# A change to a kernel

A Trainium2 kernel in raw Bass. Each change is traced through the code before it is run; then its result is given, and at the end why.

## The inputs

The reference program's inputs, by name, type and shape:

~~~text
L0_attn_hidden_states: float32 [2, 1024, 256]
L0_attn_Wq: float32 [2048, 256]
L0_attn_Wk: float32 [512, 256]
L0_attn_Wv: float32 [512, 256]
L0_attn_Wo: float32 [256, 2048]
L0_ffn_gate_w: float32 [64, 256]
L0_ffn_w_gate_up: float32 [64, 352, 256]
L0_ffn_w_down: float32 [64, 256, 176]
L0_ffn_ws_gate_up: float32 [704, 256]
L0_ffn_ws_down: float32 [256, 352]
~~~

## The kernel

This version passes the check below. Parts that the changes do not touch are left out, as marked.

~~~python
from contextlib import ExitStack
import numpy as np
import concourse.bass as bass
from concourse import mybir
F32 = mybir.dt.float32
F32R = mybir.dt.float32r
BF16 = mybir.dt.bfloat16
I32 = mybir.dt.int32
U32 = mybir.dt.uint32
ALU = mybir.AluOpType
ACT = mybir.ActivationFunctionType
AX = mybir.AxisListType
P = 128
B, S, H = 2, 1024, 256
T = B * S
HK = H // P
NH, NKV, HD = 16, 4, 128
GROUP = NH // NKV
HALF = S // 2
TILES = T // P
BT = S // P
WCOLS = (GROUP + 2) * HD
# ... lines 23 to 37 stand in the diff
MASKED = -1.0e30
KV_ROUND = 2
ROUNDS = B * NKV // KV_ROUND
# ... lines 41 to 83 left out
def attention(nc, dram, resid, consts):
    with ExitStack() as ctx:
        def sb(name, shape, dt=F32):
            return ctx.enter_context(nc.sbuf_tensor(name, shape, dt))
        def sem(name):
            return ctx.enter_context(nc.semaphore(name))
# ... lines 90 to 92 left out
        x_hi, x_lo = sb("x_hi", [P, HK, S], F32R), sb("x_lo", [P, HK, S], F32R)
# ... lines 94 to 101 left out
        turned = pair_of("turned", [P, HALF], F32)
# ... lines 103 to 106 left out
        empty = sb("empty", [P, ROW])
# ... lines 108 to 110 left out
        pt_ps = [ctx.enter_context(nc.psum_tensor(f"pt{i}", [P, 512], F32)) for i in range(2)]
        o_ps = ctx.enter_context(nc.psum_tensor("o_ps", [P, 512], F32))
        proj_ps = ctx.enter_context(nc.psum_tensor("proj_ps", [P, 512], F32))
        tables_in, resid_in = sem("tables_in"), sem("resid_in")
        x_in, w_in, wo_in, empty_out = sem("x_in"), sem("w_in"), sem("wo_in"), sem("empty_out")
        consts_made, const_step = sem("consts_made"), sem("const_step")
        x_hi_made, x_split = sem("x_hi_made"), sem("x_split")
# ... lines 118 to 142 left out
        def _(sp):
            sp.dma_start(cos[:], dram["cos"]).then_inc(tables_in, 16)
            sp.dma_start(sin[:], dram["sin"]).then_inc(tables_in, 16)
            def body(k, first, last):
# ... lines 147 to 150 left out
                for n in range(FIRST, FIRST + STEPS):
                    i = at(SPLIT_X, n)
                    if runs(i, SPLITS, first, last):
                        sp.wait_ge(x_split, now(k, SPLITS, i))
                        sp.dma_start(x_raw[:], dram["xT"][bass.ds(batch_of(k + i // SPLITS), 1), i % 2]
                                     .rearrange("o p k t -> (o p) k t")).then_inc(x_in, 16)
# ... lines 157 to 165 left out
                                     .rearrange("o p h c -> (o p) h c")).then_inc(wo_in, 16)
                    if first and n == FIRST + STEPS - 1:
                        sp.dma_start(resid[:], dram["x"].rearrange("(i p) c -> p i c", p=P)).then_inc(resid_in, 16)
# ... lines 169 to 175 stand in the diff
            sp.wait_ge(resid_in, 16)
        @block.gpsimd
        def _(pool):
            pool.sem_inc(x_split, SPLITS)
            pool.sem_inc(w_split, SPLITS)
            pool.sem_inc(wo_split, SPLITS)
            for s in (sin_made, turn_made, turn_split):
                pool.sem_inc(s, len(ROPES))
            pool.memset(ident[:], 0.0).then_inc(const_step, 1)
            pool.memset(causal[:], 0.0).then_inc(const_step, 1)
            pool.memset(empty[:], 0.0).then_inc(const_step, 1)
# ... lines 187 to 368 left out
        def _(pe):
# ... lines 370 to 381 left out
            def body(k, first, last):
# ... lines 383 to 428 left out
                for n in range(FIRST, FIRST + STEPS):
# ... lines 430 to 456 left out
                    if runs(j, PAIRS, first, last):
# ... lines 458 to 463 left out
                        for t in (range(count // 2) if n % 2 == 0 else range(count // 2, count)):
                            q0 = P if t == count - 1 else 0
                            qs = slice(q0, 2 * P)
                            mm = products(o_ps[:, qs], (v_hi[u][:, t, :], v_lo[u][:, t, :]),
                                          (pt_hi[j % 2][:, t, qs], pt_lo[j % 2][:, t, qs]), t == 0, t == count - 1)
                        if n % 2 == 1:
                            mm.then_inc(o_summed, 1)
                    use = fill_at(n)
# ... lines 472 to 477 stand in the diff
            return ctx.enter_context(nc.sbuf_tensor(name, shape, dt))
        def sem(name):
            return ctx.enter_context(nc.semaphore(name))
# ... lines 481 to 487 stand in the diff
        top_id = sb("top_id", [P, TILES, 8])
        shifted, exp_all = sb("shifted", [P, TILES, E]), sb("exp_all", [P, TILES, E])
        exp_top = sb("exp_top", [P, TILES, TOPK])
# ... lines 491 to 494 left out
        before, ones = sb("before", [P, P], BF16), sb("ones", [P, P], BF16)
        counts, counts_int = sb("counts", [P, E]), sb("counts_int", [P, E], I32)
        blocks, blocks_to, first_row = sb("blocks", [P, E]), sb("blocks_to", [P, E]), sb("first_row", [P, E])
        one_row = sb("one_row", [P, E])
        slot_of = sb("slot_of", [P, TILES, E])
# ... lines 500 to 513 stand in the diff
        moments_made, deviation_made, normed = sem("moments_made"), sem("deviation_made"), sem("normed")
        xt_turned, xt_made, logits_made = sem("xt_turned"), sem("xt_made"), sem("logits_made")
# ... lines 516 to 541 stand in the diff
            pool.memset(ones[:], 1.0).then_inc(const_step, 1)
            pool.memset(one_row[:], 1.0).then_inc(const_step, 1)
            pool.memset(goes_with[:], 1.0).then_inc(const_step, 1)
# ... lines 545 to 551 left out
            pool.iota(goes_with[:, :, :, 0], [[P, TILES], [T, WAYS]], base=0, channel_multiplier=1,
                      allow_small_or_imprecise_dtypes=True).then_inc(const_step, 1)
# ... lines 554 to 586 stand in the diff
            def then(ins):
                steps[0] += 1
                ins.then_inc(dve_step, 1)
                dve.wait_ge(dve_step, steps[0])
# ... lines 591 to 596 left out
            dve.tensor_scalar(deviation[:], moments[:, :, 1], EPS_LN, None, ALU.add).then_inc(moments_made, 1)
            dve.wait_ge(deviation_made, 1)
# ... lines 599 to 611 left out
            dve.tensor_tensor(exp_top[:], top[:, :, 0:TOPK], top[:, :, 0:1].broadcast_to([P, TILES, TOPK]),
                              ALU.subtract).then_inc(shifted_made, 1)
            dve.wait_ge(shifted_made, 1)
# ... lines 615 to 623 left out
            dve.sem_inc(mask_made, 1)
            dve.wait_ge(places_made, 1)
            then(dve.tensor_scalar(counts[:], counts_ps[:, 0:E], float(BLK - 1), None, ALU.add))
# ... lines 627 to 633 stand in the diff
            then(dve.tensor_tensor(slot_of[:], places_ps[:].rearrange("p (i e) -> p i e", e=E),
                                   first_row[:].unsqueeze(1).broadcast_to([P, TILES, E]), ALU.add))
# ... lines 636 to 638 left out
            dve.tensor_copy(slots_int[:], slots[:]).then_inc(slots_made, 1)
            dve.wait_ge(exps_made, 2)
            dve.tensor_reduce(sum_all[:], exp_all[:], AX.X, ALU.add)
            then(dve.tensor_reduce(sum_top[:], exp_top[:], AX.X, ALU.add))
            then(dve.scalar_tensor_tensor(out=sum_top[:], in0=sum_all[:], scalar=EPS_TOPK, in1=sum_top[:],
                                          op0=ALU.mult, op1=ALU.add))
# ... lines 645 to 665 stand in the diff
                    pe.wait_ge(xt_made, i - 1)
                for k in range(HK):
                    mm = nc.tensor.transpose(xt_ps[i % 2][:, k * P:(k + 1) * P], resid[:, i, k * P:(k + 1) * P], ident[:])
                mm.then_inc(xt_turned, 1)
            turn(0)
            for i in range(TILES):
                if i + 1 < TILES:
# ... lines 673 to 679 stand in the diff
            pe.wait_ge(consts_set, 1)
            picks = mask[:, (TOPK - 1) % 2]
            for i in range(TILES):
                mm = nc.tensor.matmul(counts_ps[:, 0:E], ones[:], picks[:, i, :], start=(i == 0), stop=(i == TILES - 1))
            mm.then_inc(places_made, 1)
            for i in range(TILES):
                out = places_ps[:, i * E:(i + 1) * E]
                mm = nc.tensor.matmul(out, before[:], picks[:, i, :], start=True, stop=(i == 0))
# ... lines 688 to 724 stand in the diff
        parts_in = [sem(f"parts_in{i}") for i in range(RING)]
        parts_used, dve_step = sem("parts_used"), sem("dve_step2")
        variance_made, deviation_made, normed, out_done = sem("variance_made"), sem("deviation_made"), sem("normed2"), sem("out_done")
        block = ctx.enter_context(nc.Block())
# ... lines 729 to 772 stand in the diff
                    pool.indirect_dma_start(
# ... lines 774 to 914 stand in the diff
    angle = np.concatenate([angle, angle], axis=-1).T
    sin = np.sin(angle) * HD ** -0.25
# ... lines 917 to 920 left out
        resid = ctx.enter_context(nc.sbuf_tensor("resid", [P, TILES, H], F32))
        consts = {"ident": ctx.enter_context(nc.sbuf_tensor("ident", [P, P], F32)),
                  "table": ctx.enter_context(nc.sbuf_tensor("table", [1, P + 1], I32))}
# ... lines 924 to 926 left out
def kernel(**inputs):
    import concourse.bacc as bacc
    from concourse.bass_utils import run_bass_kernel_spmd
    def given(name):
        return np.asarray(inputs[f"L0_{name}"])
    x = given("attn_hidden_states").reshape(T, H)
    cos, sin = rope_tables()
    qkv = np.concatenate([given("attn_Wq").reshape(NKV, GROUP * HD, H), given("attn_Wk").reshape(NKV, HD, H),
                          given("attn_Wv").reshape(NKV, HD, H)], axis=1)
    shared_up = given("ffn_ws_gate_up").reshape(2, SHARED, FFN, H).transpose(1, 0, 2, 3).reshape(SHARED, 2 * FFN, H)
# ... lines 937 to 944 stand in the diff
        "cos": cos, "sin": sin,
# ... lines 946 to 952 stand in the diff
    nc = bacc.Bacc("TRN2", target_bir_lowering=False, num_devices=1)
    dram = {k[3:]: nc.dram_tensor(k, v.shape, F32, kind="ExternalInput").ap() for k, v in arrays.items()}
# ... lines 955 to 961 stand in the diff
    return got.results[0]["out"]
~~~

## The check

Each version is built for the chip and then run in the instruction-level simulator with its race detector on. The run must end, and the outputs must be finite and agree with the reference within bounds. A version can fail by a data race, a semaphore race, a deadlock, NaN or inf, wrong values, a read of memory that it has not written, or a refusal by the build. The simulator fills memory that was never written with NaN and refuses most reads of bytes that still belong to an earlier tile.

## Change 1, to the kernel above

~~~diff
--- before.py
+++ after.py
@@ -23,15 +23,17 @@
 EPS_LN = 1e-5
 E, TOPK, FFN = 64, 6, 176
 SHARED = 2
-WAYS = TOPK + SHARED
+WAYS = TOPK
 TAIL = FFN - P
 UP_AT = 64
 GCOLS = 2 * P + UP_AT + TAIL
 BLK = 256
 SUB = BLK // P
-SHARED_BLOCKS = SHARED * T // BLK
-MAX_BLOCKS = SHARED_BLOCKS + T * TOPK // BLK + E - 1
-ROWS = (MAX_BLOCKS + 1) * BLK
+UNITS = SHARED * T // BLK
+MAX_BLOCKS = T * TOPK // BLK + E - 1
+LIST_BLOCKS = MAX_BLOCKS + 3
+ROWS = LIST_BLOCKS * BLK
+EMPTY_ROWS = 8
 ROW = H + 2
 SKIP = 1.0e6
 EPS_TOPK = 1e-20
@@ -169,7 +171,7 @@
                         sp.wait_ge(consts_made, 2)
                     if not first and n % 8 == 0:
                         sp.dma_start(dram["empty"][bass.ds(k * 8 + (n // 8 - 1), 1)].rearrange("o p r c -> (o p) r c"),
-                                     empty[:].unsqueeze(1).broadcast_to([P, 7, ROW])).then_inc(empty_out, 16)
+                                     empty[0:LIST_BLOCKS, :].unsqueeze(1).broadcast_to([LIST_BLOCKS, EMPTY_ROWS, ROW])).then_inc(empty_out, 16)
             run_rounds(sp, body)
             sp.wait_ge(empty_out, 16 * 8 * ROUNDS)
             sp.wait_ge(tables_in, 32)
@@ -472,6 +474,8 @@
                     if use and runs(use[1], per(use[0]), first, last):
                         fill(n, *use)
             run_rounds(pe, body)
+def done(n, back=0):
+    return n + 4 - back
 def routing(nc, dram, resid, consts):
     with ExitStack() as ctx:
         def sb(name, shape, dt=F32):
@@ -481,7 +485,7 @@
         ident = consts["ident"]
         stats, moments = sb("stats", [P, TILES, 6]), sb("moments", [P, TILES, 2])
         deviation, inv_dev = sb("deviation", [P, TILES]), sb("inv_dev", [P, TILES])
-        xt = sb("xt", [P, 2, HK, P])
+        xt = sb("xt", [P, HK, T])
         gate = sb("gate", [P, HK, E])
         logits = sb("logits", [P, TILES, E])
         top, top_at = sb("top", [P, TILES, 8]), sb("top_at", [P, TILES, 8], U32)
@@ -500,14 +504,20 @@
         product = sb("product", [P, TILES, E])
         slots, slots_int = sb("slots", [P, TILES, TOPK]), sb("slots_int", [P, TILES, TOPK], I32)
         goes_with = sb("goes_with", [P, TILES, WAYS, 2])
-        rows = sb("rows", [P, 2, WAYS, ROW])
+        rows = sb("rows", [P, TILES, WAYS, ROW])
         block_id = sb("block_id", [P, 1])
-        started, owner, owner_int = sb("started", [P, E]), sb("owner", [P, 2]), sb("owner_int", [P, 1], I32)
-        pairs, pairs_int = sb("pairs", [P, 1]), sb("pairs_int", [P, 1], I32)
+        started, owner, owner_int = sb("started", [P, E]), sb("owner", [P, 1]), sb("owner_int", [P, 1], I32)
+        triples, triples_int = sb("triples", [P, 1]), sb("triples_int", [P, 1], I32)
+        up_w, down_w = sb("shared_up", [P, SHARED, HK, GCOLS]), sb("shared_down", [P, SHARED, 2, H])
+        silu = [sb(f"shared_silu{i}", [P, 2, BLK]) for i in range(2)]
+        hidden = [sb(f"shared_hidden{i}", [P, 2, BLK]) for i in range(4)]
         logits_ps = ctx.enter_context(nc.psum_tensor("logits_ps", [P, TILES * E], F32))
         places_ps = ctx.enter_context(nc.psum_tensor("places_ps", [P, TILES * E], F32))
         xt_ps = [ctx.enter_context(nc.psum_tensor(f"xt_ps{i}", [P, 512], F32)) for i in range(2)]
         counts_ps = ctx.enter_context(nc.psum_tensor("counts_ps", [P, 512], F32))
+        gate_up_ps = [logits_ps[:, 512 * i:512 * (i + 1)] for i in range(2)]
+        tail_ps = xt_ps
+        y_ps = [places_ps[:, 512 * i:512 * (i + 1)] for i in range(2)]
         gate_in, table_out, table_in = sem("gate_in"), sem("table_out"), sem("table_in")
         consts_set, const_step, iotas = sem("consts_set"), sem("const_step"), sem("iotas")
         dve_step = sem("dve_step")
@@ -516,26 +526,23 @@
         shifted_made, exps_made = sem("shifted_made"), sem("exps_made")
         mask_made, places_made = sem("mask_made"), sem("places_made")
         slots_made, weights_made, table_made = sem("slots_made"), sem("weights_made"), sem("table_made")
-        rows_filled, rows_ready = sem("rows_filled"), sem("rows_ready")
-        sent = [sem(f"sent{i}") for i in range(2)]
-        shared_sent = [sem(f"shared_sent{i}") for i in range(2)]
+        rows_filled, rows_ready, sent = sem("rows_filled"), sem("rows_ready"), sem("sent")
+        shared_in = sem("shared_in")
+        gated, silu_made, hidden_made = sem("shared_gated"), sem("shared_silu_made"), sem("shared_hidden_made")
+        downed, added = sem("shared_downed"), sem("shared_added")
         block = ctx.enter_context(nc.Block())
-        shared_rows = dram["rows"][0:SHARED * T, :].rearrange("(s i p) c -> i s p c", s=SHARED, p=P)
         @block.sync
         def _(sp):
             sp.dma_start(gate[:], dram["gate"]).then_inc(gate_in, 16)
+            sp.dma_start(up_w[:], dram["shared_up"]).then_inc(shared_in, 16)
+            sp.dma_start(down_w[:, :, 0, :], dram["shared_down"]).then_inc(shared_in, 16)
+            sp.dma_start(down_w[0:TAIL, :, 1, :], dram["shared_down_tail"]).then_inc(shared_in, 16)
             sp.wait_ge(table_made, 1)
             sp.dma_start(dram["table"][0:P, :], owner_int[:]).then_inc(table_out, 16)
-            sp.dma_start(dram["table"][P:P + 1, :], pairs_int[0:1, :]).then_inc(table_out, 16)
+            sp.dma_start(dram["table"][P:P + 1, :], triples_int[0:1, :]).then_inc(table_out, 16)
             sp.wait_ge(table_out, 32)
             sp.dma_start(consts["table"][:], dram["table"].rearrange("r c -> c r")).then_inc(table_in, 16)
-            for i in range(TILES):
-                sp.wait_ge(rows_ready, i + 1)
-                for s in range(SHARED):
-                    sp.dma_start(shared_rows[i, s], rows[:, i % 2, TOPK + s, :]).then_inc(shared_sent[i % 2], 16)
             sp.wait_ge(table_in, 16)
-            for i in range(2):
-                sp.wait_ge(shared_sent[i], 16 * SHARED * TILES // 2)
         @block.gpsimd
         def _(pool):
             pool.memset(before[:], 1.0).then_inc(const_step, 1)
@@ -554,33 +561,37 @@
             pool.wait_ge(const_step, 8)
             pool.sem_inc(consts_set, 1)
             pool.wait_ge(slots_made, 1)
+            pool.wait_ge(rows_ready, 1)
             for i in range(TILES):
-                pool.wait_ge(rows_ready, i + 1)
                 for j in range(TOPK):
                     pool.indirect_dma_start(
                         out=dram["rows"], out_offset=bass.IndirectOffsetOnAxis(ap=slots_int[:, i, j:j + 1], axis=0),
-                        in_=rows[:, i % 2, j, :], in_offset=None, bounds_check=ROWS - 1,
-                        oob_is_err=False).then_inc(sent[i % 2], 16)
-            for i in range(2):
-                pool.wait_ge(sent[i], 16 * TOPK * TILES // 2)
+                        in_=rows[:, i, j, :], in_offset=None, bounds_check=ROWS - 1,
+                        oob_is_err=False).then_inc(sent, 16)
+            pool.wait_ge(sent, 16 * TOPK * TILES)
         @block.scalar
         def _(act):
             act.wait_ge(moments_made, 1)
             act.activation(deviation[:], deviation[:], ACT.Sqrt).then_inc(deviation_made, 1)
             for i in range(TILES):
                 act.wait_ge(xt_turned, i + 1)
-                if i >= 2:
-                    act.wait_ge(logits_made, i - 1)
-                act.activation(xt[:, i % 2].rearrange("p k t -> p (k t)"), xt_ps[i % 2][:, 0:H], ACT.Copy).then_inc(xt_made, 1)
-            act.wait_ge(shifted_made, 1)
-            act.activation(exp_all[:], shifted[:], ACT.Exp).then_inc(exps_made, 1)
-            act.activation(exp_top[:], exp_top[:], ACT.Exp).then_inc(exps_made, 1)
+                act.activation(xt[:, :, i * P:(i + 1) * P], xt_ps[i % 2][:, 0:H].rearrange("p (k t) -> p k t", k=HK),
+                               ACT.Copy).then_inc(xt_made, 1)
             for i in range(TILES):
-                if i >= 2:
-                    act.wait_ge(sent[i % 2], 16 * TOPK * (i // 2))
-                    act.wait_ge(shared_sent[i % 2], 16 * SHARED * (i // 2))
-                act.activation(rows[:, i % 2, :, 0:H], resid[:, i, :].unsqueeze(1).broadcast_to([P, WAYS, H]),
+                act.activation(rows[:, i, :, 0:H], resid[:, i, :].unsqueeze(1).broadcast_to([P, WAYS, H]),
                                ACT.Copy).then_inc(rows_filled, 1)
+                if i == TILES // 2:
+                    act.wait_ge(shifted_made, 1)
+                    act.activation(exp_all[:], shifted[:], ACT.Exp).then_inc(exps_made, 1)
+                    act.activation(exp_top[:], exp_top[:], ACT.Exp).then_inc(exps_made, 1)
+            act.sem_inc(silu_made, 3)
+            with act.Fori(0, UNITS // 4) as q:
+                for u in range(4):
+                    n = 4 * q + u
+                    act.wait_ge(gated, done(n))
+                    act.wait_ge(hidden_made, done(n, 2))
+                    nc.scalar.activation(silu[u % 2][:, 0, :], gate_up_ps[u % 2][:, 0:BLK], ACT.Silu)
+                    nc.scalar.activation(silu[u % 2][0:TAIL, 1, :], tail_ps[u % 2][0:TAIL, 0:BLK], ACT.Silu).then_inc(silu_made, 1)
         @block.vector
         def _(dve):
             steps = [0]
@@ -627,7 +638,7 @@
             then(dve.tensor_copy(counts_int[:], counts[:]))
             then(dve.tensor_scalar(counts_int[:], counts_int[:], BLK.bit_length() - 1, None, ALU.logical_shift_right))
             then(dve.tensor_copy(blocks[:], counts_int[:]))
-            then(dve.tensor_tensor_scan(blocks_to[:], one_row[:], blocks[:], float(SHARED_BLOCKS), ALU.mult, ALU.add))
+            then(dve.tensor_tensor_scan(blocks_to[:], one_row[:], blocks[:], 0.0, ALU.mult, ALU.add))
             then(dve.tensor_tensor(started[:], blocks_to[:], blocks[:], ALU.subtract))
             then(dve.tensor_scalar(first_row[:], started[:], float(BLK), None, ALU.mult))
             dve.wait_ge(places_made, 2)
@@ -645,21 +656,46 @@
             then(dve.reciprocal(sum_top[:], sum_top[:]))
             then(dve.tensor_tensor(goes_with[:, :, 0:TOPK, 1], exp_top[:],
                                    sum_top[:].unsqueeze(2).broadcast_to([P, TILES, TOPK]), ALU.mult))
-            for i in range(TILES):
-                dve.wait_ge(rows_filled, i + 1)
-                dve.tensor_copy(rows[:, i % 2, :, H:ROW], goes_with[:, i]).then_inc(rows_ready, 1)
-                if i == 0:
-                    then(dve.tensor_scalar(started[:], started[:], block_id[:], None, ALU.is_le))
-                    then(dve.tensor_reduce(owner[:, 0:1], started[:], AX.X, ALU.add))
-                    then(dve.tensor_scalar(owner[:, 1:2], block_id[:], float(SHARED_BLOCKS // SHARED), None, ALU.is_ge))
-                    then(dve.tensor_tensor(owner[:, 0:1], owner[:, 0:1], owner[:, 1:2], ALU.add))
-                    then(dve.tensor_copy(owner_int[:], owner[:, 0:1]))
-                    then(dve.tensor_copy(pairs_int[:], blocks_to[:, E - 1:E]))
-                    dve.tensor_scalar(pairs_int[:], pairs_int[:], 1, None,
-                                      ALU.logical_shift_right).then_inc(table_made, 1)
+            dve.wait_ge(rows_filled, TILES)
+            dve.tensor_copy(rows[:, :, :, H:ROW], goes_with[:]).then_inc(rows_ready, 1)
+            then(dve.tensor_scalar(started[:], started[:], block_id[:], None, ALU.is_le))
+            then(dve.tensor_reduce(owner[:], started[:], AX.X, ALU.add))
+            then(dve.tensor_scalar(owner[:], owner[:], 1.0, None, ALU.subtract))
+            then(dve.tensor_copy(owner_int[:], owner[:]))
+            then(dve.tensor_scalar(triples[:], blocks_to[:, E - 1:E], 171.0, 171.0, ALU.mult, ALU.add))
+            then(dve.tensor_copy(triples_int[:], triples[:]))
+            dve.tensor_scalar(triples_int[:], triples_int[:], 9, None,
+                              ALU.logical_shift_right).then_inc(table_made, 1)
+            dve.sem_inc(hidden_made, 3)
+            dve.sem_inc(added, 3)
+            def hide(first, u):
+                n, chunk = first + u, first // 2 + u // 2
+                dve.wait_ge(silu_made, done(n))
+                dve.wait_ge(downed, done(chunk, 2))
+                dve.tensor_tensor(hidden[u % 4][:, 0, :], silu[u % 2][:, 0, :], gate_up_ps[u % 2][:, BLK:2 * BLK], ALU.mult)
+                dve.tensor_tensor(hidden[u % 4][0:TAIL, 1, :], silu[u % 2][0:TAIL, 1, :],
+                                  tail_ps[u % 2][UP_AT:UP_AT + TAIL, 0:BLK], ALU.mult).then_inc(hidden_made, 1)
+            def add(first, u):
+                chunk = first // 2 + u // 2
+                dve.wait_ge(downed, done(chunk))
+                tok = resid[:].rearrange("p i c -> p (i c)")[:, bass.ds(chunk * (2 * H), 2 * H)]
+                dve.tensor_tensor(tok, y_ps[u // 2 % 2], tok, ALU.add).then_inc(added, 1)
+            hide(0, 0)
+            hide(0, 1)
+            with dve.Fori(0, UNITS // 4 - 1) as q:
+                for u in (2, 4):
+                    hide(4 * q, u)
+                    hide(4 * q, u + 1)
+                    add(4 * q, u - 2)
+            hide(UNITS - 4, 2)
+            hide(UNITS - 4, 3)
+            add(UNITS - 4, 0)
+            add(UNITS - 4, 2)
         @block.tensor
         def _(pe):
             pe.wait_ge(gate_in, 16)
+            pe.sem_inc(gated, 3)
+            pe.sem_inc(downed, 3)
             def turn(i):
                 pe.wait_ge(normed, i + 1)
                 if i >= 2:
@@ -673,7 +709,7 @@
                     turn(i + 1)
                 pe.wait_ge(xt_made, i + 1)
                 for k in range(HK):
-                    mm = nc.tensor.matmul(logits_ps[:, i * E:(i + 1) * E], xt[:, i % 2, k, :], gate[:, k, :],
+                    mm = nc.tensor.matmul(logits_ps[:, i * E:(i + 1) * E], xt[:, k, i * P:(i + 1) * P], gate[:, k, :],
                                           start=(k == 0), stop=(k == HK - 1))
                 mm.then_inc(logits_made, 1)
             pe.wait_ge(mask_made, 1)
@@ -688,37 +724,67 @@
                 for k in range(i):
                     mm = nc.tensor.matmul(out, ones[:], picks[:, k, :], start=False, stop=(k == i - 1))
             mm.then_inc(places_made, 1)
-def done(n, back=0):
-    return n + 3 - back
+            def gate_up(first, u):
+                n = first + u
+                pe.wait_ge(hidden_made, done(n, 2))
+                for out, c, z in ((gate_up_ps[u % 2][:, 0:BLK], 0, P), (gate_up_ps[u % 2][:, BLK:2 * BLK], P, 2 * P),
+                                  (tail_ps[u % 2][0:GCOLS - 2 * P, 0:BLK], 2 * P, GCOLS)):
+                    for k in range(HK):
+                        mm = nc.tensor.matmul(out, up_w[:, u % 2, k, c:z], xt[:, k, bass.ds((first // 2 + u // 2) * BLK, BLK)],
+                                              start=(k == 0), stop=(k == HK - 1))
+                mm.then_inc(gated, 1)
+            def down(first, u):
+                chunk = first // 2 + u // 2
+                pe.wait_ge(hidden_made, done(first + u + 1))
+                pe.wait_ge(added, done(chunk, 2))
+                for t in range(SUB):
+                    tok = slice(t * P, (t + 1) * P)
+                    out = y_ps[u // 2 % 2][:, t * H:(t + 1) * H]
+                    for v in range(SHARED):
+                        part = hidden[(u + v) % 4]
+                        nc.tensor.matmul(out, part[:, 0, tok], down_w[:, v, 0, :], start=(v == 0), stop=False)
+                        mm = nc.tensor.matmul(out, part[0:TAIL, 1, tok], down_w[0:TAIL, v, 1, :],
+                                              start=False, stop=(v == SHARED - 1))
+                mm.then_inc(downed, 1)
+            pe.wait_ge(shared_in, 48)
+            gate_up(0, 0)
+            gate_up(0, 1)
+            pe.wait_ge(slots_made, 1)
+            with pe.Fori(0, UNITS // 4 - 1) as q:
+                for u in (2, 4):
+                    gate_up(4 * q, u)
+                    gate_up(4 * q, u + 1)
+                    down(4 * q, u - 2)
+            gate_up(UNITS - 4, 2)
+            gate_up(UNITS - 4, 3)
+            down(UNITS - 4, 0)
+            down(UNITS - 4, 2)
 def experts(nc, dram, resid, consts, out):
     with ExitStack() as ctx:
         def sb(name, shape, dt=F32):
             return ctx.enter_context(nc.sbuf_tensor(name, shape, dt))
         def sem(name):
             return ctx.enter_context(nc.semaphore(name))
-        def both(name):
-            return [sem(f"{name}{i}") for i in range(2)]
+        def three(name, shape, dt=F32):
+            return [sb(f"{name}{i}", shape, dt) for i in range(3)]
         ident, table = consts["ident"], consts["table"]
-        up_w = [sb(f"up_w{i}", [P, HK, GCOLS]) for i in range(2)]
-        down_w = [sb(f"down_w{i}", [P, 2, H]) for i in range(2)]
-        x_in = [sb(f"x_in{i}", [P, SUB, ROW]) for i in range(2)]
-        xt = [sb(f"xt{i}", [P, HK, BLK]) for i in range(2)]
-        silu = [sb(f"silu{i}", [P, 2, BLK]) for i in range(2)]
-        hidden = [sb(f"hidden{i}", [P, 2, BLK]) for i in range(2)]
-        y_sb = [sb(f"y_sb{i}", [P, SUB, H]) for i in range(2)]
-        dest = [sb(f"dest{i}", [P, SUB], I32) for i in range(2)]
-        goes_with = sb("goes_with_all", [P, MAX_BLOCKS + 1, SUB, 2])
-        RING = 4
+        up_raw, up_hi, up_lo = three("up_raw", [P, HK, GCOLS]), three("up_hi", [P, HK, GCOLS], F32R), three("up_lo", [P, HK, GCOLS], F32R)
+        down_w, x_in = three("down_w", [P, 2, H]), three("x_in", [P, SUB, ROW])
+        x_hi, x_lo = three("xt_hi", [P, HK, BLK], F32R), three("xt_lo", [P, HK, BLK], F32R)
+        silu, hidden = three("silu", [P, 2, BLK]), three("hidden", [P, 2, BLK])
+        y_sb, dest, weight = three("y_sb", [P, SUB, H]), three("dest", [P, SUB], I32), three("weight", [P, SUB])
+        RING, GROUP_TILES = 4, 4
         parts = [sb(f"parts{i}", [P, WAYS, H]) for i in range(RING)]
         total = sb("total", [P, 2, H])
         stats, moments = sb("stats2", [P, TILES, 6]), sb("moments2", [P, TILES, 2])
         deviation, inv_dev = sb("deviation2", [P, TILES]), sb("inv_dev2", [P, TILES])
-        xt_ps = ctx.enter_context(nc.psum_tensor("x_ps", [P, 512], F32))
-        gate_up_ps = [ctx.enter_context(nc.psum_tensor(f"gate_up{i}", [P, 512], F32)) for i in range(2)]
-        tail_ps = [ctx.enter_context(nc.psum_tensor(f"tail{i}", [P, 512], F32)) for i in range(2)]
-        y_ps = [ctx.enter_context(nc.psum_tensor(f"y{i}", [P, 512], F32)) for i in range(2)]
-        up_in, down_in, rows_in, y_out = both("up_in"), both("down_in"), both("rows_in"), both("y_out")
-        x_turned, xt_made, goes_made = sem("x_turned"), sem("xt_made"), sem("goes_made")
+        x_ps = ctx.enter_context(nc.psum_tensor("x_ps", [P, 512], F32))
+        gate_up_ps = [ctx.enter_context(nc.psum_tensor(f"gate_up{i}", [P, 512], F32)) for i in range(3)]
+        tail_ps = [ctx.enter_context(nc.psum_tensor(f"tail{i}", [P, 512], F32)) for i in range(3)]
+        y_ps = ctx.enter_context(nc.psum_tensor("y_ps", [P, 512], F32))
+        up_in, down_in, rows_in, y_out = ([sem(f"{name}{i}") for i in range(3)] for name in ("up_in", "down_in", "rows_in", "y_out"))
+        x_turned, x_hi_made, x_split, noted = sem("x_turned"), sem("xt_hi_made"), sem("xt_split"), sem("noted")
+        up_hi_made, up_split = sem("up_hi_made"), [sem(f"up_split{k}") for k in range(HK)]
         gated, silu_made, hidden_made = sem("gated"), sem("silu_made"), sem("hidden_made")
         downed, y_made, y_sent = sem("downed"), sem("y_made"), sem("y_sent")
         send_begun, all_sent = sem("send_begun"), sem("all_sent")
@@ -729,44 +795,69 @@
         row_blocks = dram["rows"].rearrange("(n p s) c -> n p s c", p=P, s=SUB)
         results = dram["results"].rearrange("(j i p) c -> i p j c", j=WAYS, p=P)
         out_tiles = out.rearrange("b (i p) c -> (b i) p c", p=P)
-        def pairs_of(eng):
-            return eng.value_load(table[0:1, P:P + 1], min_val=SHARED_BLOCKS // 2, max_val=MAX_BLOCKS // 2)
+        def triples_of(eng):
+            return eng.value_load(table[0:1, P:P + 1], min_val=T * TOPK // BLK // 3, max_val=(MAX_BLOCKS + 1) // 3)
+        def block_of(i, u):
+            return 3 * i + u, u % 3, i + u // 3 + 1
+        def store(sp, g):
+            sp.wait_ge(normed, GROUP_TILES * (g + 1))
+            tiles = slice(g * GROUP_TILES, (g + 1) * GROUP_TILES)
+            sp.dma_start(out_tiles[tiles].rearrange("i p c -> p i c"), resid[:, tiles, :]).then_inc(out_done, 16)
         @block.sync
         def _(sp):
-            def load_rows(n, buf, count):
-                sp.wait_ge(x_turned, done(n, 2))
-                sp.wait_ge(goes_made, done(n, 2))
+            def expert_of(n):
+                return sp.value_load(table[0:1, bass.ds(n, 1)], min_val=0, max_val=E - 1)
+            def load_rows(i, u):
+                n, buf, _ = block_of(i, u)
+                sp.wait_ge(x_turned, done(n, 3))
+                sp.wait_ge(noted, done(n, 3))
                 sp.dma_start(x_in[buf][:], row_blocks[bass.ds(n, 1)].rearrange("o p s c -> (o p) s c")).then_inc(rows_in[buf], 16)
-            def load_weights(n, buf):
-                e = sp.value_load(table[0:1, bass.ds(n, 1)], min_val=0, max_val=E + SHARED - 1)
-                sp.wait_ge(gated, done(n, 2))
-                sp.dma_start(up_w[buf][:], dram["up"][bass.ds(e, 1)].rearrange("o p k c -> (o p) k c")).then_inc(up_in[buf], 16)
-                sp.wait_ge(downed, done(n, 2))
+            def load_up(i, u):
+                n, buf, _ = block_of(i, u)
+                e = expert_of(n)
+                for k in range(HK):
+                    sp.wait_ge(up_split[k], done(n, 3))
+                sp.dma_start(up_raw[buf][:], dram["up"][bass.ds(e, 1)].rearrange("o p k c -> (o p) k c")).then_inc(up_in[buf], 16)
+            def load_down(i, u):
+                n, buf, _ = block_of(i, u)
+                e = expert_of(n)
+                sp.wait_ge(downed, done(n, 3))
                 sp.dma_start(down_w[buf][:, 0, :], dram["down"][bass.ds(e, 1)].rearrange("o p c -> (o p) c")).then_inc(down_in[buf], 16)
                 sp.dma_start(down_w[buf][0:TAIL, 1, :], dram["down_tail"][bass.ds(e, 1)].rearrange("o p c -> (o p) c")).then_inc(down_in[buf], 16)
-            pairs = pairs_of(sp)
-            load_rows(0, 0, 0)
-            load_weights(0, 0)
-            load_rows(1, 1, 0)
-            with sp.Fori(0, pairs) as i:
-                for u in range(2):
-                    n = 2 * i + (1 + u)
-                    load_weights(n, (1 + u) % 2)
-                    load_rows(n + 1, u, 0)
+            triples = triples_of(sp)
+            load_up(0, 0)
+            load_rows(0, 0)
+            load_up(0, 1)
+            load_rows(0, 1)
+            load_down(0, 0)
+            load_up(0, 2)
+            with sp.Fori(0, triples) as i:
+                for u in range(1, 4):
+                    load_rows(i, u + 1)
+                    load_up(i, u + 2)
+                    load_down(i, u)
             sp.wait_ge(all_sent, 1)
             for t in range(TILES):
                 if t >= RING:
                     sp.wait_ge(parts_used, t - RING + 1)
                 sp.dma_start(parts[t % RING][:], results[t]).then_inc(parts_in[t % RING], 16)
-            for t in range(TILES):
-                sp.wait_ge(normed, t + 1)
-                sp.dma_start(out_tiles[t], resid[:, t, :]).then_inc(out_done, 16)
-            sp.wait_ge(out_done, 16 * TILES)
+                if t >= 2 * GROUP_TILES and t % GROUP_TILES == 0:
+                    store(sp, t // GROUP_TILES - 2)
+            store(sp, TILES // GROUP_TILES - 2)
+            store(sp, TILES // GROUP_TILES - 1)
+            sp.wait_ge(out_done, 16 * (TILES // GROUP_TILES))
         @block.gpsimd
         def _(pool):
-            pool.sem_inc(y_sent, 2)
+            pool.sem_inc(up_split[0], 3)
+            pool.sem_inc(y_sent, 3)
             last_row = pool.to_reg(WAYS * T - 1)
-            def send(n, buf):
+            def split_up(i, u):
+                n, buf, _ = block_of(i, u)
+                pool.wait_ge(up_hi_made, done(n))
+                pool.tensor_tensor(up_lo[buf][:, 0, :], up_raw[buf][:, 0, :], up_hi[buf][:, 0, :].bitcast(F32),
+                                   ALU.subtract).then_inc(up_split[0], 1)
+            def send(i, u):
+                n, buf, _ = block_of(i, u)
                 pool.wait_ge(y_made, done(n))
                 pool.sem_inc(send_begun, 1)
                 for s in range(SUB):
@@ -774,141 +865,194 @@
                         out=dram["results"], out_offset=bass.IndirectOffsetOnAxis(ap=dest[buf][:, s:s + 1], axis=0),
                         in_=y_sb[buf][:, s, :], in_offset=None, bounds_check=last_row,
                         oob_is_err=False).then_inc(y_out[buf], 16)
-            def sent(buf, count):
+            def landed(i, u):
+                _, buf, count = block_of(i, u)
                 pool.wait_ge(y_out[buf], 16 * SUB * count)
                 pool.sem_inc(y_sent, 1)
-            pairs = pairs_of(pool)
+            triples = triples_of(pool)
+            for u in range(3):
+                split_up(0, u)
+            split_up(1, 0)
             send(0, 0)
-            with pool.Fori(0, pairs) as i:
-                sent(0, i + 1)
-                send(2 * i + 1, 1)
-                sent(1, i + 1)
-                send(2 * i + 2, 0)
-            sent(0, pairs + 1)
+            with pool.Fori(1, triples) as i:
+                for u in range(-1, 2):
+                    split_up(i, u + 2)
+                    send(i, u - 1)
+                    landed(i, u - 2)
+            for u in range(-1, 1):
+                split_up(triples, u + 2)
+                send(triples, u - 1)
+                landed(triples, u - 2)
+            send(triples, 0)
+            landed(triples, -1)
+            landed(triples, 0)
             pool.sem_inc(all_sent, 1)
         @block.scalar
         def _(act):
-            act.sem_inc(xt_made, 2)
-            act.sem_inc(silu_made, 2)
-            def turned(n, buf):
+            act.sem_inc(x_hi_made, 3)
+            act.sem_inc(up_hi_made, 3)
+            act.sem_inc(silu_made, 3)
+            def x_upper(i, u):
+                n, buf, _ = block_of(i, u)
                 act.wait_ge(x_turned, done(n))
-                act.wait_ge(gated, done(n, 2))
-                nc.scalar.activation(xt[buf][:].rearrange("p k t -> p (k t)"), xt_ps[:], ACT.Copy).then_inc(xt_made, 1)
-            def gate(n, buf):
+                act.wait_ge(gated, done(n, 3))
+                nc.scalar.activation(x_hi[buf][:].rearrange("p k t -> p (k t)"), x_ps[:], ACT.Copy).then_inc(x_hi_made, 1)
+            def up_upper(i, u):
+                n, buf, count = block_of(i, u)
+                act.wait_ge(up_in[buf], 16 * count)
+                act.wait_ge(gated, done(n, 3))
+                nc.scalar.activation(up_hi[buf][:], up_raw[buf][:], ACT.Copy).then_inc(up_hi_made, 1)
+            def gate(i, u):
+                n, buf, _ = block_of(i, u)
                 act.wait_ge(gated, done(n))
-                act.wait_ge(hidden_made, done(n, 2))
+                act.wait_ge(hidden_made, done(n, 3))
                 nc.scalar.activation(silu[buf][:, 0, :], gate_up_ps[buf][:, 0:BLK], ACT.Silu)
                 nc.scalar.activation(silu[buf][0:TAIL, 1, :], tail_ps[buf][0:TAIL, 0:BLK], ACT.Silu).then_inc(silu_made, 1)
-            pairs = pairs_of(act)
-            turned(0, 0)
+            triples = triples_of(act)
+            up_upper(0, 0)
+            x_upper(0, 0)
+            up_upper(0, 1)
+            x_upper(0, 1)
             gate(0, 0)
-            turned(1, 1)
-            with act.Fori(0, pairs) as i:
-                for u in range(2):
-                    n = 2 * i + (1 + u)
-                    gate(n, (1 + u) % 2)
-                    turned(n + 1, u)
-            act.wait_ge(variance_made, 1)
-            nc.scalar.activation(deviation[:], deviation[:], ACT.Sqrt).then_inc(deviation_made, 1)
+            up_upper(0, 2)
+            with act.Fori(0, triples) as i:
+                for u in range(1, 4):
+                    x_upper(i, u + 1)
+                    gate(i, u)
+                    up_upper(i, u + 2)
+            for g in range(TILES // GROUP_TILES):
+                act.wait_ge(variance_made, g + 1)
+                tiles = slice(g * GROUP_TILES, (g + 1) * GROUP_TILES)
+                nc.scalar.activation(deviation[:, tiles], deviation[:, tiles], ACT.Sqrt).then_inc(deviation_made, 1)
         @block.vector
         def _(dve):
-            dve.sem_inc(goes_made, 2)
-            dve.sem_inc(hidden_made, 2)
-            dve.sem_inc(y_made, 2)
-            def note(n, buf, count):
+            dve.sem_inc(x_split, 3)
+            dve.sem_inc(noted, 3)
+            dve.sem_inc(up_split[1], 3)
+            dve.sem_inc(hidden_made, 3)
+            dve.sem_inc(y_made, 3)
+            def x_lower(i, u):
+                n, buf, _ = block_of(i, u)
+                dve.wait_ge(x_hi_made, done(n))
+                dve.tensor_tensor(x_lo[buf][:].rearrange("p k t -> p (k t)"), x_ps[:],
+                                  x_hi[buf][:].rearrange("p k t -> p (k t)").bitcast(F32), ALU.subtract).then_inc(x_split, 1)
+            def note(i, u):
+                n, buf, count = block_of(i, u)
                 dve.wait_ge(rows_in[buf], 16 * count)
-                dve.tensor_copy(goes_with[:, bass.ds(n, 1)].rearrange("p o s c -> p (o s) c"), x_in[buf][:, :, H:ROW]).then_inc(goes_made, 1)
-            def hide(n, buf):
+                dve.wait_ge(y_sent, done(n, 3))
+                dve.tensor_copy(dest[buf][:], x_in[buf][:, :, H])
+                dve.tensor_copy(weight[buf][:], x_in[buf][:, :, H + 1]).then_inc(noted, 1)
+            def split_up(i, u):
+                n, buf, _ = block_of(i, u)
+                dve.wait_ge(up_hi_made, done(n))
+                dve.tensor_tensor(up_lo[buf][:, 1, :], up_raw[buf][:, 1, :], up_hi[buf][:, 1, :].bitcast(F32),
+                                  ALU.subtract).then_inc(up_split[1], 1)
+            def hide(i, u):
+                n, buf, _ = block_of(i, u)
                 dve.wait_ge(silu_made, done(n))
-                dve.wait_ge(downed, done(n, 2))
+                dve.wait_ge(downed, done(n, 3))
                 dve.tensor_tensor(hidden[buf][:, 0, :], silu[buf][:, 0, :], gate_up_ps[buf][:, BLK:2 * BLK], ALU.mult)
                 dve.tensor_tensor(hidden[buf][0:TAIL, 1, :], silu[buf][0:TAIL, 1, :], tail_ps[buf][UP_AT:UP_AT + TAIL, 0:BLK],
                                   ALU.mult).then_inc(hidden_made, 1)
-            def weigh(n, buf):
+            def weigh(i, u):
+                n, buf, _ = block_of(i, u)
                 dve.wait_ge(downed, done(n))
-                dve.wait_ge(y_sent, done(n, 2))
-                dve.wait_ge(goes_made, done(n))
-                dve.tensor_copy(dest[buf][:], goes_with[:, bass.ds(n, 1), :, 0].rearrange("p o s -> p (o s)"))
-                for s in range(SUB):
-                    ins = dve.tensor_tensor(y_sb[buf][:, s, :], y_ps[buf][:, s * H:(s + 1) * H],
-                                            goes_with[:, bass.ds(n, 1), s, 1].broadcast_to([P, H]), ALU.mult)
-                ins.then_inc(y_made, 1)
-            pairs = pairs_of(dve)
-            note(0, 0, 1)
+                dve.wait_ge(noted, done(n))
+                dve.tensor_tensor(y_sb[buf][:], y_ps[:].rearrange("p (s c) -> p s c", s=SUB),
+                                  weight[buf][:].unsqueeze(2).broadcast_to([P, SUB, H]), ALU.mult).then_inc(y_made, 1)
+            triples = triples_of(dve)
+            split_up(0, 0)
+            x_lower(0, 0)
+            note(0, 0)
+            split_up(0, 1)
+            x_lower(0, 1)
+            note(0, 1)
             hide(0, 0)
-            note(1, 1, 1)
-            with dve.Fori(0, pairs) as i:
-                hide(2 * i + 1, 1)
-                note(2 * i + 2, 0, i + 2)
-                weigh(2 * i, 0)
-                hide(2 * i + 2, 0)
-                note(2 * i + 3, 1, i + 2)
-                weigh(2 * i + 1, 1)
-            weigh(2 * pairs, 0)
+            split_up(0, 2)
+            with dve.Fori(0, triples) as i:
+                for u in range(1, 4):
+                    x_lower(i, u + 1)
+                    hide(i, u)
+                    weigh(i, u - 1)
+                    note(i, u + 1)
+                    split_up(i, u + 2)
+            weigh(triples, 0)
             steps = [0]
             def then(ins):
                 steps[0] += 1
                 ins.then_inc(dve_step, 1)
                 dve.wait_ge(dve_step, steps[0])
+            def norm(g):
+                tiles = slice(g * GROUP_TILES, (g + 1) * GROUP_TILES)
+                dve.wait_ge(deviation_made, g + 1)
+                then(dve.reciprocal(inv_dev[:, tiles], deviation[:, tiles]))
+                for t in range(g * GROUP_TILES, (g + 1) * GROUP_TILES):
+                    dve.tensor_scalar(resid[:, t, :], resid[:, t, :], moments[:, t, 0:1], inv_dev[:, t:t + 1],
+                                      ALU.subtract, ALU.mult).then_inc(normed, 1)
             for t in range(TILES):
                 dve.wait_ge(parts_in[t % RING], 16 * (t // RING + 1))
-                ins = dve.tensor_reduce(total[:, t % 2, :], parts[t % RING][:].rearrange("p j c -> p c j"), AX.X, ALU.add)
-                ins.then_inc(parts_used, 1)
+                dve.tensor_reduce(total[:, t % 2, :], parts[t % RING][:].rearrange("p j c -> p c j"), AX.X,
+                                  ALU.add).then_inc(parts_used, 1)
                 dve.wait_ge(parts_used, t + 1)
                 then(dve.tensor_tensor(resid[:, t, :], resid[:, t, :], total[:, t % 2, :], ALU.add))
                 then(dve.bn_stats(stats[:, t, :], resid[:, t, :]))
                 then(dve.bn_aggr(moments[:, t, :], stats[:, t, :]))
-            dve.tensor_scalar(deviation[:], moments[:, :, 1], EPS_LN, None, ALU.add).then_inc(variance_made, 1)
-            dve.wait_ge(deviation_made, 1)
-            then(dve.reciprocal(inv_dev[:], deviation[:]))
-            for t in range(TILES):
-                dve.tensor_scalar(resid[:, t, :], resid[:, t, :], moments[:, t, 0:1], inv_dev[:, t:t + 1],
-                                  ALU.subtract, ALU.mult).then_inc(normed, 1)
+                g = t // GROUP_TILES
+                if t % GROUP_TILES == GROUP_TILES - 1:
+                    tiles = slice(g * GROUP_TILES, (g + 1) * GROUP_TILES)
+                    dve.tensor_scalar(deviation[:, tiles], moments[:, tiles, 1], EPS_LN, None, ALU.add).then_inc(variance_made, 1)
+                if t % GROUP_TILES == 0 and g > 0:
+                    norm(g - 1)
+            norm(TILES // GROUP_TILES - 1)
         @block.tensor
         def _(pe):
-            pe.sem_inc(x_turned, 2)
-            pe.sem_inc(gated, 2)
-            pe.sem_inc(downed, 2)
-            def turn(n, buf, count):
+            pe.sem_inc(x_turned, 3)
+            pe.sem_inc(gated, 3)
+            pe.sem_inc(downed, 3)
+            def turn(i, u):
+                n, buf, count = block_of(i, u)
                 pe.wait_ge(rows_in[buf], 16 * count)
-                pe.wait_ge(xt_made, done(n, 1))
+                pe.wait_ge(x_split, done(n, 1))
                 for k in range(HK):
                     for s in range(SUB):
-                        mm = nc.tensor.transpose(xt_ps[:, k * BLK + s * P:k * BLK + (s + 1) * P],
+                        mm = nc.tensor.transpose(x_ps[:, k * BLK + s * P:k * BLK + (s + 1) * P],
                                                  x_in[buf][:, s, k * P:(k + 1) * P], ident[:])
                 mm.then_inc(x_turned, 1)
-            def gate_up(n, buf, count):
-                pe.wait_ge(up_in[buf], 16 * count)
-                pe.wait_ge(xt_made, done(n))
-                pe.wait_ge(hidden_made, done(n, 2))
+            def gate_up(i, u):
+                n, buf, _ = block_of(i, u)
+                pe.wait_ge(x_split, done(n))
+                for k in range(HK):
+                    pe.wait_ge(up_split[k], done(n))
+                pe.wait_ge(hidden_made, done(n, 3))
                 for out, c, z in ((gate_up_ps[buf][:, 0:BLK], 0, P), (gate_up_ps[buf][:, BLK:2 * BLK], P, 2 * P),
                                   (tail_ps[buf][0:GCOLS - 2 * P, 0:BLK], 2 * P, GCOLS)):
                     for k in range(HK):
-                        mm = nc.tensor.matmul(out, up_w[buf][:, k, c:z], xt[buf][:, k, :], start=(k == 0), stop=(k == HK - 1))
+                        nc.tensor.matmul(out, up_hi[buf][:, k, c:z], x_hi[buf][:, k, :], start=(k == 0), stop=False)
+                        nc.tensor.matmul(out, up_hi[buf][:, k, c:z], x_lo[buf][:, k, :], start=False, stop=False)
+                        mm = nc.tensor.matmul(out, up_lo[buf][:, k, c:z], x_hi[buf][:, k, :], start=False, stop=(k == HK - 1))
                 mm.then_inc(gated, 1)
-            def down(n, buf, count):
+            def down(i, u):
+                n, buf, count = block_of(i, u)
                 pe.wait_ge(down_in[buf], 32 * count)
                 pe.wait_ge(hidden_made, done(n))
-                pe.wait_ge(y_made, done(n, 2))
+                pe.wait_ge(y_made, done(n, 1))
                 for s in range(SUB):
                     tok = slice(s * P, (s + 1) * P)
-                    nc.tensor.matmul(y_ps[buf][:, s * H:(s + 1) * H], hidden[buf][:, 0, tok], down_w[buf][:, 0, :],
+                    nc.tensor.matmul(y_ps[:, s * H:(s + 1) * H], hidden[buf][:, 0, tok], down_w[buf][:, 0, :],
                                      start=True, stop=False)
-                    mm = nc.tensor.matmul(y_ps[buf][:, s * H:(s + 1) * H], hidden[buf][0:TAIL, 1, tok], down_w[buf][0:TAIL, 1, :],
+                    mm = nc.tensor.matmul(y_ps[:, s * H:(s + 1) * H], hidden[buf][0:TAIL, 1, tok], down_w[buf][0:TAIL, 1, :],
                                           start=False, stop=True)
                 mm.then_inc(downed, 1)
-            pairs = pairs_of(pe)
-            turn(0, 0, 1)
-            gate_up(0, 0, 1)
-            turn(1, 1, 1)
-            with pe.Fori(0, pairs) as i:
-                gate_up(2 * i + 1, 1, i + 1)
-                turn(2 * i + 2, 0, i + 2)
-                down(2 * i, 0, i + 1)
-                gate_up(2 * i + 2, 0, i + 2)
-                turn(2 * i + 3, 1, i + 2)
-                down(2 * i + 1, 1, i + 1)
-            down(2 * pairs, 0, pairs + 1)
+            triples = triples_of(pe)
+            turn(0, 0)
+            gate_up(0, 0)
+            turn(0, 1)
+            with pe.Fori(0, triples) as i:
+                for u in range(1, 4):
+                    gate_up(i, u)
+                    turn(i, u + 1)
+                    down(i, u - 1)
+            down(triples, 0)
 def rope_tables():
     inv = (1.0 / 10000.0 ** (np.arange(0, HD, 2, dtype=np.float64) / HD)).astype(np.float32)
     angle = (np.arange(S, dtype=np.float32)[:, None] * inv[None, :]).astype(np.float64)
@@ -937,8 +1081,9 @@
     up = np.concatenate([shared_up, given("ffn_w_gate_up")], axis=0)
     gap = np.zeros((E + SHARED, UP_AT - TAIL, H), up.dtype)
     up = np.concatenate([up[:, 0:P], up[:, FFN:FFN + P], up[:, P:FFN], gap, up[:, FFN + P:]], axis=1)
-    shared_down = given("ffn_ws_down").reshape(H, SHARED, FFN).transpose(1, 0, 2)
-    down = np.concatenate([shared_down, given("ffn_w_down")], axis=0).transpose(0, 2, 1)
+    up = up.reshape(E + SHARED, GCOLS, HK, P).transpose(0, 3, 2, 1)
+    shared_down = given("ffn_ws_down").reshape(H, SHARED, FFN).transpose(2, 1, 0)
+    down = given("ffn_w_down").transpose(0, 2, 1)
     arrays = {
         "x": x,
         "xT": x.reshape(B, 2, HALF, HK, P).transpose(0, 1, 4, 3, 2),
@@ -946,7 +1091,8 @@
         "w": qkv.reshape(NKV, WCOLS, HK, P).transpose(0, 3, 2, 1),
         "wo": given("attn_Wo").reshape(H, NKV, GROUP, HD).transpose(1, 3, 2, 0),
         "gate": given("ffn_gate_w").reshape(E, HK, P).transpose(2, 1, 0),
-        "up": up.reshape(E + SHARED, GCOLS, HK, P).transpose(0, 3, 2, 1),
+        "shared_up": up[0:SHARED].transpose(1, 0, 2, 3), "up": up[SHARED:],
+        "shared_down": shared_down[0:P], "shared_down_tail": shared_down[P:],
         "down": down[:, 0:P], "down_tail": down[:, P:],
     }
     arrays = {f"in_{k}": np.ascontiguousarray(v) for k, v in arrays.items()}
@@ -955,7 +1101,7 @@
     dram["rows"] = nc.dram_tensor("rows_dram", (ROWS, ROW), F32, kind="Internal").ap()
     dram["results"] = nc.dram_tensor("results_dram", (WAYS * T, H), F32, kind="Internal").ap()
     dram["table"] = nc.dram_tensor("table_dram", (P + 1, 1), I32, kind="Internal").ap()
-    dram["empty"] = dram["rows"][SHARED * T:, :].rearrange("(n p r) c -> n p r c", p=P, r=7)
+    dram["empty"] = dram["rows"].rearrange("(n p r) c -> n p r c", p=LIST_BLOCKS, r=EMPTY_ROWS)
     out = nc.dram_tensor("out", (B, S, H), F32, kind="ExternalOutput").ap()
     build(nc, dram, out)
     got = run_bass_kernel_spmd(nc, [arrays], core_ids=[0])
~~~

### Trace

1. The hunks in order.
 - Constants: WAYS 8→6, MAX_BLOCKS=48+63=111, LIST_BLOCKS=114, ROWS=29184.
 - `empty` DMA: 114 partitions × 8 rows.
 - New `done` returns n+4-back.
 - Routing buffers: whole `xt`, whole `rows`, shared weights, silu/hidden rings; PSUM aliases of logits_ps, xt_ps, places_ps.
 - Routing engines: shared experts computed here and added into `resid`; one `sent`; the exp moves between row fills.
 - Experts: rings of three, F32R hi/lo split, three gate_up/tail banks, one y bank, `triples` loops, grouped norm and store.
 - Host: `up`/`down` split into shared and routed; `dram["empty"]` covers all rows.

2. Do the empties cover the list? 29184/(114·8)=32 slices, and `16 * 8 * ROUNDS` with ROUNDS=4 counts 32 DMAs, indexed `k * 8 + (n // 8 - 1)`. The old area was 112·256/(128·7)=32 too. Every row is initialised; the source is [114,8,258] on both sides.

3. Space. Routing: rows 16·6·258·4=99072, xt 16384, weights 11776+4096, silu 4096, hidden 8192, resid 16384, five [16,64] fp32 tiles 20480, mask about 4096. That makes about 185 KB plus the tiles not listed, under the roughly 208 KiB usable. Banks: logits 2, places 2, xt 2, counts 1. Experts PSUM: 1+3+3+1=8 banks, exactly full.

4. Does `xt` without waits race? ACT fills xt tile i after `xt_turned` i+1, to a private place; xt_ps reuse is still held by `pe.wait_ge(xt_made, i - 1)`. The logits matmul waits `xt_made` i+1. Rows fills read resid after all sixteen turns, each of which waited `normed`. ACT stops at i=8 for `shifted_made`, which needs logits only, while DVE waits `rows_filled` after the exps. No cycle.

5. Do the PSUM aliases overwrite live data? gate_up(0,0) writes logits_ps and xt_ps. PE has by then passed `mask_made`, and the mask comes after `shifted_made`; xt_ps was drained by xt_made 16. The exact lines that read logits_ps are left out, but the mask follows from the logits, and a `logits` SBUF tile exists. y_ps overlays places_ps: `pe.wait_ge(slots_made, 1)` stands before the first down, and slots depend on slot_of, the reader of places_ps. counts_ps is not aliased.

6. Shared loop by hand, 16 units, 8 chunks. PE: units 0,1; q=0: 2,3, down chunk 0, 4,5, down 1; q=1: 6–9, chunks 2,3; q=2: 10–13, chunks 4,5; then 14,15, chunks 6,7. DVE hides and adds in the same sequence; ACT runs four trips of four units.
 - Unit 4 rewrites hidden[0]: `dve.wait_ge(downed, done(chunk, 2))` with chunk 2 asks 4, meaning chunk 0 is down. PE reaches down 0 after unit 3, which needs hidden 1. No cycle.
 - Unit 2 rewrites gate_up_ps[0]: `hidden_made` 4 means unit 0 was hidden, and hide 0 followed silu 0.
 - Tail: down chunk 7 wants `added` 9, chunk 5, which DVE adds in q=2. Unit 14 wants chunk 5 down, reached in q=2.
 Each bank's groups run one after another, so a start clears no open group, as the Trainium skill's PSUM page requires for groups sharing a bank.

7. Does `add` disturb resid readers? Its first call follows `dve.wait_ge(rows_filled, TILES)`, so ACT is done, and ACT had waited for PE's turns. Column chunk·512 covers tiles 2c and 2c+1; y_ps holds t·256. Shapes agree. The host layouts match: up [P,2,HK,368], shared_down (FFN,2,H) cut at 128. Parts 0:48 only are read in the tails of `silu`, `hidden` and `down_w`. `shared_in` 48 needs all three DMAs.

8. Are the table and triples right? Starts begin at 0; the owner is count minus 1, from 0 to 63, and empty experts resolve to the later one. 171(B+1)>>9 for B+1≤112 gives floor((B+1)/3): 112 gives 37.4→37. Blocks processed are 0..3·triples, at least B in all three residues. With triples 37, load_rows reaches block 112, below 114, and load_up reaches entry 113, below 128. Minimum 16 holds since B≥48.

9. Ring reuse in experts. Initial credits are 3, so done(n,3)=n+1 asks for block n-3.
 - up_raw: both `up_split[k]` of n-3; the ACT read came before those.
 - up_hi: `gated` n-3, which itself waited for both splits. x_hi and x_lo alike through `x_split`.
 - x_in: both `x_turned` and `noted`.
 - dest: `y_sent` n-3 in note; y_sb is covered by the same DVE order, since note(n) precedes weigh(n).
 - x_ps: `done(n, 1)` on x_split; y_ps: `done(n, 1)` on y_made. gate_up banks: hidden n-3.

10. Can the orders deadlock? DVE's note 3 waits for landed 0. Pool has split 0..3, send 0, split 4, send 1, landed 0. Split 4 needs ACT's upper 4, after gate 2 and x_upper 3; those need turn 3, which needs rows 3 and x_split 2, all before note 3. Load_up 4 needs the splits of block 1. Send 1 needs weigh 1, which stands before note 3. The chain is open; a general n has the same distances. At the end Pool's splits reach 3t+2, as do load_up, up_upper and DVE's split. Sends reach 3t and landed 3t. Negative u: -2 gives buffer 1 and count i, the right completion number.

11. Is each operand legal? Pool's subtraction touches SBUF only, respecting the rule that GpSimd cannot reach PSUM. x_lower and weigh have one PSUM input each; hide's inputs at partitions 0 and 64 lie in different memories, so the two-SBUF-quadrant hazard is not met. F32R tiles are read by DVE and Pool through bitcast(F32), and attention has F32R tiles as well. Three products hh, hl, lh keep the precision.

12. The ending. store(0) at t=8 wants normed 4, from norm(0) at DVE t=4, whose parts are loaded. store(1) at t=12 follows norm(1) at t=8. Stores 2 and 3 come after the loop, and 64 on `out_done` matches. Variance group g is signalled after its fourth tile's waited bn_aggr. parts are [P,6,H], matching results with WAYS 6.

13. Weighing: no fault found. The riskiest access is gate_up(0,0) overwriting logits_ps while DVE may still use the logits; `pe.wait_ge(mask_made, 1)` closes it as far as printed lines show. Next is y_ps over places_ps, closed by `slots_made`. The residual risk is an unseen line or a builder rule on F32R. The forecast is a pass.

Verdict before the run: it passes the check (chance of passing: 83 in 100).

### Result

The version passed the check.

## Why change 1 passed

A near version deadlocked:

~~~text
DeadlockException: Deadlock detected!
simulate(): machine quiescent with 7 timeline(s) still parked — deadlock:
  Core 0: DVE waits for PL, PL waits for DVE.
  The program has branches, so an instruction said to be still to come may never run.
  Core 0: DVE is stuck at I-10552 (TensorCopy, kernel.py:938): y_sent (Sem189) is 2 and must be >= 3. PL I-10345 (EventSemaphore, just before kernel.py:866) adds 1 on each pass of its loop, and PL is stuck in that loop at I-10349; 5 more instructions would add to it.
[cut]
~~~

From that version to this one:

~~~diff
--- before.py
+++ after.py
@@ -850,7 +850,5 @@
         def _(pool):
             pool.sem_inc(up_split[0], 3)
-            pool.sem_inc(y_sent, 1)
-            pool.sem_inc(y_out[1], 16 * SUB)
-            pool.sem_inc(y_out[2], 16 * SUB)
+            pool.sem_inc(y_sent, 3)
             last_row = pool.to_reg(WAYS * T - 1)
             def split_up(i, u):
@@ -870,17 +868,22 @@
             def landed(i, u):
                 _, buf, count = block_of(i, u)
-                pool.wait_ge(y_out[buf], 16 * SUB * (count + (1 if buf else 0)))
+                pool.wait_ge(y_out[buf], 16 * SUB * count)
                 pool.sem_inc(y_sent, 1)
             triples = triples_of(pool)
             for u in range(3):
                 split_up(0, u)
-            with pool.Fori(0, triples) as i:
-                for u in range(1, 4):
+            split_up(1, 0)
+            send(0, 0)
+            with pool.Fori(1, triples) as i:
+                for u in range(-1, 2):
                     split_up(i, u + 2)
-                    landed(i, u - 3)
                     send(i, u - 1)
-            landed(triples, -2)
+                    landed(i, u - 2)
+            for u in range(-1, 1):
+                split_up(triples, u + 2)
+                send(triples, u - 1)
+                landed(triples, u - 2)
+            send(triples, 0)
             landed(triples, -1)
-            send(triples, 0)
             landed(triples, 0)
             pool.sem_inc(all_sent, 1)
@@ -929,9 +932,11 @@
             dve.sem_inc(hidden_made, 3)
             dve.sem_inc(y_made, 3)
-            def take_rows(i, u):
-                n, buf, count = block_of(i, u)
+            def x_lower(i, u):
+                n, buf, _ = block_of(i, u)
                 dve.wait_ge(x_hi_made, done(n))
                 dve.tensor_tensor(x_lo[buf][:].rearrange("p k t -> p (k t)"), x_ps[:],
                                   x_hi[buf][:].rearrange("p k t -> p (k t)").bitcast(F32), ALU.subtract).then_inc(x_split, 1)
+            def note(i, u):
+                n, buf, count = block_of(i, u)
                 dve.wait_ge(rows_in[buf], 16 * count)
                 dve.wait_ge(y_sent, done(n, 3))
@@ -958,14 +963,17 @@
             triples = triples_of(dve)
             split_up(0, 0)
-            take_rows(0, 0)
+            x_lower(0, 0)
+            note(0, 0)
             split_up(0, 1)
-            take_rows(0, 1)
+            x_lower(0, 1)
+            note(0, 1)
             hide(0, 0)
             split_up(0, 2)
             with dve.Fori(0, triples) as i:
                 for u in range(1, 4):
-                    take_rows(i, u + 1)
+                    x_lower(i, u + 1)
                     hide(i, u)
                     weigh(i, u - 1)
+                    note(i, u + 1)
                     split_up(i, u + 2)
             weigh(triples, 0)
~~~

The near version broke in the ring of waits between Vector's `note` and the Pool queue. `note(i, u)` waits `y_sent` for `done(n, 3)`, that is n+1.

In the near version Pool gave one credit, and `take_rows` put the note before `hide` and `weigh`. Block 2's note needed 3. Pool's first trip raised `y_sent` to 2 by its prefilled `landed`, then reached `send(0, 0)`, which needs weigh 0. That weigh stood behind note 2 on Vector. The message fits: `y_sent` "is 2 and must be >= 3"; that Pool's I-10349 is the `y_made` wait is likely, as the message does not name it.

Now `pool.sem_inc(y_sent, 3)` lets notes 0 to 2 through. Note 3 needs 4, so `landed` of block 0, which Pool reaches after `split_up` 4 and `send` 1. `send` 1 needs weigh 1, and the loop issues `weigh(i, u - 1)` before `note(i, u + 1)`, so weigh 1 precedes note 3. With the old `take_rows` order the new Pool sequence would block there (not run).

The rule comes from the code's own queue order and wait values, confirmed by the message: nothing a wait depends on may stand behind it on its own queue.

The trace in hindsight. Step 10 decided it: it walked note 3 to landed 0, `send` 1 and weigh 1, and found weigh 1 first on Vector. Recounted, its ends also hold: splits to 3t+2, sends and landed to 3t.

Step 3 is false in "weights 11776+4096": `shared_up` is 2·2·368·4 = 5888 bytes, so the listed sum is 178688, not about 185 KB; the space verdict stands. Step 13 ranks the `logits_ps` reuse riskiest, while the near run shows the `y_sent` ring broke.

Step 5 rests on left-out readers of `logits_ps`, and step 3's mask size on a left-out line. The pass settles both doubts for the check's build and simulator, along with the F32R operands; it is no run on the chip.

To carry over. When a change alters buffer credits or moves a wait on one queue of a looped pipeline, follow the first wait beyond the credits through the other queue's order, and check that every producer it needs is issued earlier on the waiting queue.
